# A change to a kernel

A Trainium2 kernel in Tile. Each change is traced through the code before it is run; then its result is given, and at the end why.

## The inputs

From the reference program:

~~~python
kernel_name = 'mk_gnn_preln_d1_gnn_r8_719f78'
~~~

The reference program's inputs, by name, type and shape:

~~~text
x: float32 [12500, 128]
src: int32 [212500]
dst: int32 [212500]
edge_attr_128: float32 [212500, 128]
edge_weight1: float32 [212500, 1]
L0_gnn_Wq: float32 [128, 128]
L0_gnn_bq: float32 [128]
L0_gnn_Wk: float32 [128, 128]
L0_gnn_bk: float32 [128]
L0_gnn_Wv: float32 [128, 128]
L0_gnn_bv: float32 [128]
L0_gnn_Wo: float32 [128, 128]
L0_gnn_bo: float32 [128]
L0_gnn_lam: float32 []
~~~

## The kernel

This version passes the check below. Parts that the changes do not touch are left out, as marked.

~~~python
from contextlib import ExitStack
import concourse.bass as bass
import concourse.tile as tile
from concourse import mybir
from concourse._compat import with_exitstack
F32 = mybir.dt.float32
BF = mybir.dt.bfloat16
I32 = mybir.dt.int32
AF = mybir.ActivationFunctionType
ALU = mybir.AluOpType
AX = mybir.AxisListType
PSUM = bass.MemoryType.PSUM
DRAM = bass.MemoryType.DRAM
# ... lines 14 to 20 left out
def general_path(ctx: ExitStack, tc: tile.TileContext, x, src, dst, edge_attr,
                              edge_weight, Wq, bq, Wk, bk, Wv, bv, Wo, bo, lam, out):
    nc = tc.nc
    N, F = x.shape
    E = src.shape[0]
    P = 128
    NH = -(-N // P)
    NREST = N - (NH - 1) * P
    NPART, NFIN = 14, 7
# ... lines 30 to 38 left out
    R = 32
    LOG, ATT, DST = 24, 24, 25
    consts = ctx.enter_context(tc.tile_pool(name="consts", bufs=1))
    dram = ctx.enter_context(tc.tile_pool(name="dram", bufs=1, space=DRAM))
# ... lines 43 to 49 left out
    ident_b = consts.tile([P, P], BF, name="ident_b")
    nc.vector.tensor_copy(ident_b, ident)
    ident_hi = consts.tile([P, P], BF, name="ident_hi")
    nc.vector.tensor_scalar(ident_hi, ident, float(P), None, op0=ALU.mult)
    earlier = consts.tile([P, P], F32, name="earlier")
    nc.vector.tensor_scalar(earlier, jp, 0.0, None, op0=ALU.is_lt)
    later = consts.tile([P, P], F32, name="later")
    nc.vector.tensor_scalar(later, jp, 0.0, None, op0=ALU.is_gt)
    slots = consts.tile([P, P], BF, name="slots")
# ... lines 59 to 69 left out
    def node_rows(t, lo, hi):
        return t[lo * P:hi * P, :].rearrange("(h p) f -> p h f", p=P)
    nc.vector.memset(x_sb[:, NH - 1, :], 0.0)
    for lo in range(0, NH, NPART):
        hi = min(lo + NPART, NH - 1)
        nc.sync.dma_start(x_sb[:, lo:hi, :], node_rows(x, lo, hi))
# ... lines 76 to 87 left out
    with tc.tile_pool(name="wload", bufs=2) as wload, \
            tc.tile_pool(name="wps", bufs=2, space=PSUM) as wps:
        for w, to in ((Wq, wqv[:, 0, :]), (Wv, wqv[:, 1, :]), (Wk, wk), (Wo, wo)):
# ... lines 91 to 95 left out
    edges = tc.alloc_tile_pool(name="edges", bufs=1)
# ... lines 97 to 103 left out
    lo_b = edges.tile([P, J + 1], BF, name="lo_b")
    hi_b = edges.tile([P, J + 1], BF, name="hi_b")
    with tc.tile_pool(name="prep", bufs=1) as prep:
# ... lines 107 to 126 left out
    def one_hots(pool, j, nb, p):
        oh_lo = pool.tile([P, B, P], BF, name="oh_lo")
        oh_hi = pool.tile([P, B, NH], BF, name="oh_hi")
# ... lines 130 to 135 left out
    with tc.tile_pool(name="node", bufs=2) as node, \
            tc.tile_pool(name="node_ps", bufs=2, space=PSUM) as node_ps, \
            tc.tile_pool(name="hist", bufs=4) as hist, \
            tc.tile_pool(name="hist_ps", bufs=1, space=PSUM) as hist_ps:
        for lo in range(0, NH, NPART):
            mean = node.tile([P, NPART, 2], F32, name="mean")
            inv = node.tile([P, NPART, 1], F32, name="inv")
            for i in range(NPART):
                stats = node.tile([P, 6], F32, name="stats", bufs=4)
                nc.vector.bn_stats(stats, x_sb[:, lo + i, :])
                nc.vector.bn_aggr(mean[:, i, :], stats)
            nc.scalar.activation(inv, mean[:, :, 1:2], AF.Sqrt, bias=eps)
            nc.vector.reciprocal(inv, inv)
            q_sb = node.tile([P, NPART, F], F32, name="q_sb")
            for i in range(NPART):
                h = node.tile([P, F], F32, name="h", bufs=3)
                nc.vector.tensor_scalar(h, x_sb[:, lo + i, :], mean[:, i, 0:1], inv[:, i, :],
                                        op0=ALU.subtract, op1=ALU.mult)
                h_ps = node_ps.tile([P, P], F32, name="h_ps")
                nc.tensor.transpose(h_ps, h, ident)
                hT = node.tile([P, P], F32, name="hT", bufs=3)
# ... lines 157 to 172 left out
        upto = hist.tile([P, NH], F32, name="upto", bufs=1)
        nc.vector.tensor_tensor_scan(upto, degree, zeros, 0.0, op0=ALU.add, op1=ALU.add)
        before_ps = hist_ps.tile([P, 1], F32, name="before_ps")
        nc.tensor.matmul(before_ps, later, upto[:, NH - 1:NH], start=True, stop=True)
        before = hist.tile([P, 1], F32, name="before", bufs=1)
        nc.vector.tensor_copy(before, before_ps)
        nc.vector.tensor_scalar(end, upto, before, None, op0=ALU.add)
# ... lines 180 to 192 left out
    with tc.tile_pool(name="work", bufs=3) as work, \
            tc.tile_pool(name="tables", bufs=3) as tables, \
            tc.tile_pool(name="edge_ps", bufs=1, space=PSUM) as edge_ps:
        whole = edge_attr[:J * P, :].rearrange("(p j) f -> p j f", p=P)
        table = start
        for j, nb, p in groups:
# ... lines 199 to 204 left out
            for b in range(nb):
                for i, idx in ((0, src_i), (1, dst_i)):
                    nc.gpsimd.indirect_dma_start(
                        out=qq[:p, b, i, :], out_offset=None, in_=q_table,
                        in_offset=bass.IndirectOffsetOnAxis(ap=idx[:p, j + b:j + b + 1], axis=0))
            oh_lo, oh_hi = one_hots(work, j, nb, p)
            loT_ps = edge_ps.tile([P, B, P], BF, name="loT_ps")
# ... lines 212 to 226 left out
            for b in range(nb):
# ... lines 228 to 231 left out
                nc.vector.scalar_tensor_tensor(same[:p, :p], same_ps[:p, b, :p],
                                               dst_f[:p, j + b:j + b + 1], earlier[:p, :p],
                                               op0=ALU.is_equal, op1=ALU.mult,
                                               accum_out=at[:p, 0, b:b + 1])
            for b in range(nb):
                own = work.tile([P, NH], F32, name="own", bufs=2)
                nc.vector.scalar_tensor_tensor(own[:p], slots[:p, :NH], hi_b[:p, j + b:j + b + 1],
                                               first_ps[:p, b, :], op0=ALU.is_equal, op1=ALU.mult,
# ... lines 240 to 257 left out
            nc.vector.tensor_reduce(line[:p, :nb, :LOG],
                                    prod[:p, :nb].rearrange("p b i (h d) -> p b (i h) d", d=DIM),
                                    AX.X, ALU.add)
# ... lines 261 to 263 left out
            for b in range(nb):
                put = nc.gpsimd.indirect_dma_start(
                    out=ordered, out_offset=bass.IndirectOffsetOnAxis(ap=row[:p, b:b + 1], axis=0),
# ... lines 267 to 270 left out
    W = 512
# ... lines 272 to 274 left out
    with tc.tile_pool(name="scan", bufs=2) as scan, \
            tc.tile_pool(name="scan_ps", bufs=2, space=PSUM) as scan_ps, \
            tc.tile_pool(name="back_ps", bufs=2, space=PSUM) as back_ps:
        last_d, last_m, last_den, last_num = None, None, None, None
        for s in range(NS):
            ls = scan.tile([P, 4, C, R], F32, name="ls", bufs=3)
            nc.sync.dma_start(ls.rearrange("p g c r -> p g (c r)"), lists[s])
            for c0 in range(0, C, NB):
# ... lines 283 to 310 left out
                nc.vector.tensor_tensor_scan(m[:, 1:], far, l_ps, m[:, 0:1], op0=ALU.add, op1=ALU.max)
                fall = scan.tile([P, W], F32, name="fall")
                nc.gpsimd.tensor_tensor(fall, m[:, :W], far, op=ALU.add)
# ... lines 314 to 323 left out
                nc.vector.tensor_tensor_scan(den, keep, e, 0.0 if last_den is None else last_den,
                                             op0=ALU.mult, op1=ALU.add)
                nc.vector.tensor_tensor_scan(num, keep, ew, 0.0 if last_num is None else last_num,
                                             op0=ALU.mult, op1=ALU.add)
# ... lines 328 to 338 left out
    with tc.tile_pool(name="ends", bufs=1) as ends, \
            tc.tile_pool(name="fin", bufs=2) as fin, \
            tc.tile_pool(name="fin_ps", bufs=2, space=PSUM) as fin_ps:
# ... lines 342 to 346 left out
        for g in range(4):
# ... lines 348 to 352 left out
            nc.vector.scalar_tensor_tensor(spot[:, g, :], e_g, -1.0, valid[:, g, :], op0=ALU.add,
                                           op1=ALU.mult)
        nc.vector.tensor_scalar(pen, valid, -1.0, FAR, op0=ALU.add, op1=ALU.mult)
        rows = to_rows(ends, spot, [P, 4, NH], "rows")
        for lo in range(0, NH, NFIN):
            st = fin.tile([P, NFIN, 4, 3 * R], F32, name="st", bufs=3)
            for i in range(NFIN):
                for g in range(4):
                    nc.gpsimd.indirect_dma_start(
                        out=st[:, i, g, :], out_offset=None, in_=states,
                        in_offset=bass.IndirectOffsetOnAxis(ap=rows[:, g, lo + i:lo + i + 1], axis=0))
            part = slice(lo, lo + NFIN)
            top = fin.tile([P, NFIN, LOG], F32, name="top")
            for g in range(4):
                m_g = st[:, :, g, 0:LOG]
# ... lines 368 to 374 left out
            for g in range(4):
                w_g = fin.tile([P, NFIN, LOG], F32, name="w_g")
                nc.vector.tensor_sub(w_g, st[:, :, g, 0:LOG], top)
                nc.scalar.activation(w_g, w_g, AF.Exp, scale=SCALE)
                for i in range(2):
                    part_g = st[:, :, g, (i + 1) * R:(i + 1) * R + LOG]
# ... lines 381 to 399 left out
            for i in range(0, NFIN, B):
# ... lines 401 to 412 left out
                nc.vector.scalar_tensor_tensor(o[:, :nb], o[:, :nb], SLOPE, o[:, :nb], op0=ALU.mult,
                                               op1=ALU.max)
                nc.vector.tensor_add(y[:, i:i + nb], o[:, :nb], x_sb[:, lo + i:lo + i + nb, :])
            hi = min(lo + NFIN, NH - 1)
            nc.sync.dma_start(node_rows(out, lo, hi), y[:, :hi - lo, :])
# ... lines 418 to 420 left out
def ordered_path(ctx: ExitStack, tc: tile.TileContext, flag, x, src, dst, edge_attr, edge_weight,
                 Wq, bq, Wk, bk, Wv, bv, Wo, bo, lam, out):
    nc = tc.nc
    N, F = x.shape
    E = src.shape[0]
    P = 128
    NI = -(-N // P)
    NP = P * NI
    BE, JN = 512, 4
    NB = -(-E // BE)
    S = 5
    T = (NB + S - 1) // S
    G = T - 1
# ... lines 434 to 438 left out
    W = 42
    K3 = 3 * W
    H3 = 3 * HEADS
    R = S * H3
    HEAD = 64
    NU, CU = NI // 2, 7
    CH = 2 * CU
    UN = 2 * P
    LAST = N // 2 - (NU - 1) * P
    assert NI % 2 == 0 and NU % CU == 0 and N % 2 == 0 and 96 <= LAST < P
# ... lines 449 to 454 left out
        of = parts_of(u)
        t = -(-(UN * (u + 1) + NEAR - START * of[0]) // RATE)
        return t + 2 if len(of) == 1 and t < T else None
    dram = ctx.enter_context(tc.tile_pool(name="dram", bufs=1, space=DRAM))
    q_table = dram.tile([NP, F], F32, name="q_table")
    q3_table = dram.tile([3 * NP, F], BF, name="q3_table")
    rel_d = dram.tile([NB, BE], BF, name="rel_d")
    far_d = dram.tile([NB * BE + JN], BF, name="far_d")
    sums = [dram.tile([NP, 2, 2 * H3], F32, name=f"sums{i}") for i in range(S)]
    pinned = {}
    def pin(inst):
        engine = str(inst.ins.engine)
        if engine in pinned:
            tc.add_manual_dep(inst.ins, pinned[engine], mybir.DependencyInfo(
                mybir.DependencyClass.NoSync, mybir.DependencyReason.DATA), reason="in order")
        pinned[engine] = inst.ins.name
        return inst
    consts = ctx.enter_context(tc.tile_pool(name="consts", bufs=1))
# ... lines 473 to 475 left out
    pin(nc.vector.tensor_scalar(ident, jp, 0.0, None, op0=ALU.is_equal))
# ... lines 477 to 485 left out
    nc.vector.tensor_reduce(third, threes, AX.X, ALU.add)
    before = consts.tile([P, 1], F32, name="before")
    nc.vector.tensor_scalar(before, third, -1.0, None, op0=ALU.mult)
    ones3 = consts.tile([3, P], BF, name="ones3")
    nc.vector.memset(ones3, 1.0)
    wq, wv, wk, wo = [consts.tile([P, F], F32, name=n) for n in ("wq", "wv", "wk", "wo")]
    b3 = consts.tile([3, 3, F], BF, name="b3")
    bv3, bk3, bo3 = [b3[:, i, None, :].to_broadcast([3, JN, F]) for i in range(3)]
    bq_all = consts.tile([P, F], F32, name="bq_all")
    inv = consts.tile([P, NI], F32, name="inv")
    shift = consts.tile([P, NI], F32, name="shift")
    blank = jp.bitcast(F32)[:, :2 * 2 * H3]
    nc.vector.memset(blank, 0.0)
    src_i = consts.tile([P, NB, JN], I32, name="src_i")
    att_t = consts.tile([P, NB, JN], F32, name="att_t")
    K4 = 1 + S * JN
    shows = consts.tile([K4, JN, S, W], BF, name="shows")
    ends_t = [consts.tile([K4, P], BF, name=f"ends_t{i}") for i in range(2)]
    for to in ends_t:
        nc.vector.memset(to[0:1, :], 1.0)
    bases = consts.tile([1, T, S], I32, name="bases")
    tops = consts.tile([1, T, S], I32, name="tops")
    heads = consts.tile([1, T, S], I32, name="heads")
    LOOK, QQ = 12, 19
    end = S * G
    edges = ctx.enter_context(ExitStack())
    gath = edges.enter_context(tc.tile_pool(name="gath", bufs=QQ))
    load = edges.enter_context(tc.tile_pool(name="load", bufs=2))
    def rows_in(to, t, q):
        top, cut = (RW - 1) * RC, 96
        pin(q.dma_start(to[0:cut, :], t[:cut * RC].rearrange("(r c) -> r c", c=RC)))
        pin(q.dma_start(to[cut:RW - 1, :], t[cut * RC:top].rearrange("(r c) -> r c", c=RC)))
        pin(q.dma_start(to[RW - 1:RW, :E - top], t[None, top:E]))
    qqs, st, eas, behind, base_v = {}, {}, {}, {}, {}
    def block_rows(t):
        lo = t if t < G else t - 1
        return lo, slice(0, S * G) if t < G else slice(1, S * G + 1)
    def fetch(t):
        if t >= T:
            return
        at, part = block_rows(t)
        relb = None
        if t < G:
            relb = load.tile([K3, S, BE], BF, name="relb")
            pin(nc.sync.dma_start(relb, rel_d[part].rearrange("(s b) e -> s b e", b=G)
                                  [None, :, at, :].to_broadcast([K3, S, BE])))
        far = load.tile([R, BE + 1], BF, name="far", bufs=4)
        lo = t * BE
        of = bass.AP(far_d.tensor, far_d.offset + lo, [[G * BE, S], [0, H3], [1, BE + 1]])
        pin(nc.sync.dma_start(far, of))
        _, base_v[t] = nc.values_load_multi_w_load_instructions(
# ... lines 537 to 548 stand in the diff
            pin(nc.sync.dma_start(
                ea, edge_attr[:end * BE, :].rearrange("(s b p j) f -> p s b (j f)", s=S, b=G, p=P)
                [:, :, t, :]))
    def gather(g):
        if g < end:
            qq = gath.tile([P, JN, F], F32, name="qq")
            for j in range(JN):
                rows = pin(nc.gpsimd.indirect_dma_start(
                    out=qq[:, j, :], out_offset=None, in_=q_table,
                    in_offset=bass.IndirectOffsetOnAxis(
                        ap=src_i[:, g % S * G + g // S, j:j + 1], axis=0)))
                if (g - LOOK, j) in behind:
                    tc.add_manual_dep(rows.ins, behind[g - LOOK, j], mybir.DependencyInfo(
                        mybir.DependencyClass.Sync, mybir.DependencyReason.SCHED_ONLY),
                        reason="close behind the products")
            qqs[g] = qq
    few = {}
    def fetch_few():
        few["i"] = consts.tile([EL, 2], I32, name="few_i")
        for i, t in enumerate((src, dst)):
            pin(nc.sync.dma_start(few["i"][:, i:i + 1], t[end * BE:, None]))
    def gather_few():
        rows = gath.tile([P, JN, F], F32, name="qq")[:EL]
        few["q"], few["ea"] = rows[:, 0:2, :], rows[:, 2, :]
        pin(nc.sync.dma_start(few["ea"], edge_attr[end * BE:, :]))
        for i in range(2):
            pin(nc.gpsimd.indirect_dma_start(
                out=few["q"][:, i, :], out_offset=None, in_=q_table,
                in_offset=bass.IndirectOffsetOnAxis(ap=few["i"][:, i:i + 1], axis=0)))
    def units(t, lo, n, c):
        return t[lo * 2 * P:(lo + n) * 2 * P, :].rearrange("(u p k) c -> p u (k c)", p=P, k=2)
    def nodes_in(to, lo, n, q):
        to = to.rearrange("p (u k) f -> p u (k f)", k=2)
        full = min(lo + n, NU - 1) - lo
        if full < n:
            nc.gpsimd.memset(to[96:, full:, :], 0.0)
            pin(q.dma_start(to[:LAST, full, :],
                            x[(NU - 1) * 2 * P:, :].rearrange("(p k) f -> p (k f)", k=2)))
        pin(q.dma_start(to[:, :full, :], units(x, lo, full, F)))
    with tc.tile_pool(name="prep", bufs=1) as prep, \
            tc.tile_pool(name="node", bufs=2) as node, \
            tc.tile_pool(name="prep_ps", bufs=2, space=PSUM) as prep_ps, \
            tc.tile_pool(name="node_ps", bufs=3, space=PSUM) as node_ps:
        lam_sb = prep.tile([RW, 1], F32, name="lam_sb")
        pin(nc.sync.dma_start(lam_sb, lam[None, :].to_broadcast([RW, 1])))
        w_in = prep.tile([P, 4, F], F32, name="w_in")
        pin(nc.sync.dma_start(w_in[:, 0, :], Wq))
# ... lines 596 to 602 left out
        xq = prep.tile([P, NI, F], F32, name="xq")
        LOADS = [0, 2, 4] + list(range(CU, NU + 1, CU))
        for lo, hi in zip(LOADS, LOADS[1:]):
            nodes_in(xq[:, 2 * lo:2 * hi, :], lo, hi - lo, nc.sync)
# ... lines 607 to 637 left out
        def show():
# ... lines 639 to 641 left out
            nc.vector.tensor_scalar(shows, of, 0.0, -1.0, op0=ALU.is_equal, op1=ALU.mult)
# ... lines 643 to 646 left out
        def turn_edges(of, to, which=range(RB)):
# ... lines 648 to 657 left out
        def of_tile():
            return prep.tile([P, RC], BF, name="of", bufs=2)[:RW]
        def edges_0():
# ... lines 661 to 663 left out
            turn_edges(src_f, src_i, [a])
        def edges_1():
            turn_src(3)
            step = got["step"] = prep.tile([RW, RC + 1], F32, name="step", tag="step")
            pin(nc.gpsimd.tensor_sub(step, dst_f[:, 1:], dst_f[:, :RC + 1]))
        def edges_1a():
            turn_src(0)
        def edges_1b():
            turn_src(1)
        def edges_1c():
            turn_src(2)
        def edges_2():
            turn_edges(weight, att_t, (0, 1))
        def edges_2b():
            turn_edges(weight, att_t, (2, 3))
        def edges_3():
            of = got["cuts"] = of_tile()
            pin(nc.gpsimd.tensor_scalar(of, got["step"][:, :RC], 0.0, -FAR, op0=ALU.is_gt, op1=ALU.mult))
            base_c = prep.tile([RW, RB], F32, name="base_c")
            pin(nc.vector.tensor_copy(base_c, dst_f[:, 1:RC + 1:BE]))
            for a in range(RB):
                part = rel[:, a * BE:(a + 1) * BE]
                pin(nc.vector.tensor_scalar(part, part, base_c[:, a:a + 1], 1.0, op0=ALU.subtract,
                                            op1=ALU.add))
            rel_b = got["rel_b"] = of_tile().rearrange("r (a e) -> r a e", a=RB)
            pin(nc.gpsimd.tensor_copy(rel_b.rearrange("r a (j p) -> r a j p", j=JN),
                                      rel.rearrange("r (a p j) -> r a j p", a=RB, j=JN)))
        def edges_4():
            pin(nc.sync.dma_start(far_d[:NB * BE].rearrange("(r c) -> r c", c=RC), got["cuts"]))
            pin(nc.sync.dma_start(far_d[None, NB * BE:], got["cuts"][0:1, 0:JN]))
            pin(nc.sync.dma_start(rel_d.rearrange("(r a) e -> r a e", a=RB), got["rel_b"]))
        def edges_5():
            bad = got["bad"] = prep.tile([RW, 1], F32, name="bad")
            pin(nc.vector.tensor_reduce(bad, got["step"][:, :RC], AX.X, ALU.min))
        def turn_w(i, to):
            w_ps = prep_ps.tile([P, F], F32, name="t_ps")
            pin(nc.tensor.transpose(w_ps, w_in[:, i, :], ident))
            pin(nc.scalar.copy(to, w_ps))
        def turn_ws():
            for i, to in ((1, wv), (2, wk), (3, wo)):
                turn_w(i, to)
        def biases():
            terms = prep.tile([1, 3, 3, F], BF, name="terms", tag="terms")
            rest = prep.tile([1, 3, F], F32, name="rest")
            pin(nc.vector.tensor_copy(terms[:, 0], b_row))
            pin(nc.vector.tensor_sub(rest, b_row, terms[:, 0]))
            pin(nc.vector.tensor_copy(terms[:, 1], rest))
# ... lines 711 to 731 stand in the diff
            pin(nc.scalar.activation(of, sq, AF.Sqrt, bias=eps, scale=1.0 / F))
            pin(nc.vector.reciprocal(of, of))
            pin(nc.vector.scalar_tensor_tensor(shift[:, lo:hi], total, -0.5, of, op0=ALU.mult,
                                               op1=ALU.mult))
        GN = -(-NI // JN)
        hTs = {}
        def tiles_of(g):
# ... lines 739 to 750 stand in the diff
            for b, i in enumerate(tiles_of(g)):
                pin(nc.tensor.transpose(h_ps[:, b, :], xq[:, i, :], ident))
            hT = hTs[g] = node.tile([P, JN, P], F32, name="hT", bufs=2)
            pin(nc.scalar.activation(hT[:, :n], h_ps[:, :n], AF.Relu))
        def nodes_q(g):
            n = len(tiles_of(g))
            q_ps = node_ps.tile([P, JN, F], F32, name="q_ps")
            for b in range(n):
                pin(nc.tensor.matmul(q_ps[:, b, :], hTs[g][:, b, :], wq, start=(b == 0),
                                     stop=(b == n - 1)))
            q = xq[:, g * JN:g * JN + n, :]
            pin(nc.vector.tensor_add(q, q_ps[:, :n], bq_all[:, None, :].to_broadcast([P, n, F])))
            pin(nc.sync.dma_start(units(q_table, g * 2, n // 2, F),
                                  q.rearrange("p (u k) f -> p u (k f)", k=2)))
            del hTs[g]
        q3s = {}
        def terms_q(g):
            if g < GN:
                n = len(tiles_of(g))
                q = xq[:, g * JN:g * JN + n, :]
                q3 = node.tile([P, JN, 3, F], BF, name="q3", bufs=4)
                q3 = q3s[g] = q3[:, :n]
                pin(nc.scalar.copy(q3[:, :, 0, :], q))
                pin(nc.vector.tensor_sub(q, q, q3[:, :, 0, :]))
            if g > 0:
                n = len(tiles_of(g - 1))
                q = xq[:, (g - 1) * JN:(g - 1) * JN + n, :]
                q3 = q3s.pop(g - 1)
                pin(nc.scalar.copy(q3[:, :, 1, :], q))
                pin(nc.vector.tensor_sub(q3[:, :, 2, :], q, q3[:, :, 1, :]))
                lo = (g - 1) * JN * P
# ... lines 782 to 800 stand in the diff
            if 0 <= g + 1 < GN:
# ... lines 802 to 809 stand in the diff
                fetch_edges(0)
                fetch_few()
        for g in range(LOOK):
            gather(g)
        gather_few()
        edges_4()
        for g in range(GN + 1):
            terms_q(g)
            if g == 3:
                fetch(0)
            if g == 2:
                edges_5()
        bad = got["bad"]
        found = prep.tile([1, 8], F32, name="found")
        bad_ps = prep_ps.tile([1, P], F32, name="t_ps")
        pin(nc.tensor.transpose(bad_ps[:, :RW], bad, ident[:RW, :RW]))
        nc.vector.tensor_reduce(found[:, 0:1], bad_ps[:, :RW], AX.X, ALU.min)
        nc.vector.tensor_scalar(found[:, 0:1], found[:, 0:1], 0.0, None, op0=ALU.is_lt)
        base_f = prep.tile([1, T, S], F32, name="base_f", tag="terms")
        pin(nc.vector.tensor_copy(base_f, bases))
        top_f = tops.bitcast(F32)
        pin(nc.vector.tensor_copy(top_f, tops))
        head_f = heads.bitcast(F32)
        pin(nc.vector.tensor_copy(head_f, heads))
        nc.vector.tensor_sub(head_f[:, 1:], head_f[:, 1:], top_f[:, :T - 1])
        nc.vector.tensor_reduce(found[:, 6:7], head_f[:, 1:].rearrange("o t s -> o (t s)"), AX.X, ALU.min)
        nc.vector.tensor_scalar(found[:, 6:7], found[:, 6:7], 0.5, None, op0=ALU.is_lt)
        nc.vector.tensor_sub(top_f, top_f, base_f)
        nc.vector.tensor_reduce(found[:, 1:2], top_f.rearrange("o t s -> o (t s)"), AX.X, ALU.max)
        nc.vector.tensor_scalar(found[:, 1:2], found[:, 1:2], float(W) - 0.5, None, op0=ALU.is_gt)
        halo = prep.tile([1, 8], F32, name="halo")
        nc.vector.tensor_tensor(halo[:, 1:S], base_f[:, 0, 1:S], base_f[:, 1, 1:S], op=ALU.is_equal)
        nc.vector.tensor_reduce(found[:, 2:3], halo[:, 1:S], AX.X, ALU.max)
        nc.vector.tensor_sub(halo[:, 0:S - 2], base_f[:, 1, 2:S], base_f[:, 0, 1:S - 1])
        nc.vector.tensor_scalar(halo[:, 0:S - 2], halo[:, 0:S - 2], float(W) - 0.5, None, op0=ALU.is_lt)
        nc.vector.tensor_reduce(found[:, 3:4], halo[:, 0:S - 2], AX.X, ALU.max)
        far = top_f
        nc.vector.tensor_sub(far, base_f, due)
        nc.vector.tensor_reduce(found[:, 4:5], far, AX.XY, ALU.min)
        nc.vector.tensor_scalar(found[:, 4:5], found[:, 4:5], -float(NEAR), None, op0=ALU.is_lt)
        nc.vector.tensor_reduce(found[:, 5:6], far[:, 0:2], AX.XY, ALU.max)
        nc.vector.tensor_scalar(found[:, 5:6], found[:, 5:6], float(NEAR), None, op0=ALU.is_gt)
        nc.vector.tensor_reduce(found[:, 7:8], found[:, 0:7], AX.X, ALU.max)
        nc.vector.tensor_copy(flag, found[:, 7:8])
    fin = ctx.enter_context(tc.tile_pool(name="fin", bufs=2))
    def unit_in(to, u):
        to = to.rearrange("p k f -> p (k f)")
# ... lines 857 to 870 left out
    class Nodes:
# ... lines 872 to 875 left out
        def load_x(self, to=None):
# ... lines 877 to 879 left out
        def load_sums(self, to=None, more=None):
            self.ab = fin.tile([P, JN, 2, 2 * H3], F32, name="ab", bufs=3) if to is None else to
            for i, u in enumerate(self.of):
                both = slice(2 * i, 2 * i + 2)
                of = parts_of(u)
                def rows(s):
                    return (sums[s][u * UN:(u + 1) * UN].rearrange("(p k) i c -> p k (i c)", p=P))
                pin(nc.sync.dma_start(self.ab[:, both].rearrange("p k i c -> p k (i c)"), rows(of[0])))
                if len(of) > 1:
                    pin(nc.scalar.dma_start(more[:, both].rearrange("p k i c -> p k (i c)"), rows(of[1])))
        def normalize(self, lo, hi):
            if lo == 0 and self.h is None:
                self.h = fin.tile([P, JN, F], F32, name="h", bufs=4)
            for b in range(lo, min(hi, self.n)):
                n = 2 * self.of[b // 2] + b % 2
                pin(nc.scalar.activation(self.h[:, b, :], self.x[:, b, :], AF.Relu,
                                         bias=shift[:, n:n + 1], scale=inv[:, n:n + 1]))
        def scores(self):
            n = self.n
            score = self.score = fin.tile([P, JN, HEADS], F32, name="score")
            scores_of(self.ab[:, :n], score[:, :n])
# ... lines 901 to 940 left out
    for t in range(0, T - 1, 2):
        if len(todo) > 1 and todo[1][0] <= t:
            pairs[t] = Nodes([todo.pop(0)[1], todo.pop(0)[1]])
    rest = [u for _, u in todo] + [u for u in range(NU) if stored_at(u) is None]
    rest = [Nodes(rest[i:i + 2]) for i in range(0, len(rest), 2)]
    with tc.tile_pool(name="work", bufs=2) as work, \
            tc.tile_pool(name="scan", bufs=2) as scan, \
            tc.tile_pool(name="ps", bufs=1, space=PSUM) as ps:
        ks, eTs, qds, q_ps, ohs, lTs = {}, {}, {}, {}, {}, {}
        def one_hots(g):
            if g < end:
                oh = ohs[g] = work.tile([K3, BE], BF, name="oh", bufs=5)
                d = st[g // S]["relb"][:, g % S, :]
                pin(nc.scalar.activation(d, d, AF.Abs, bias=before[:K3]))
# ... lines 955 to 962 left out
        def project(g):
# ... lines 964 to 968 left out
            del eTs[g]
        def spread_q(g):
            s, d = g % S, st[g // S]
            qd_ps = q_ps[g] = ps.tile([P, JN, F], F32, name="qd_ps", bufs=2)
            for j in range(JN):
                pin(nc.tensor.matmul(qd_ps[:, j, :], ohs[g][:, j * P:(j + 1) * P],
                                     d["win"][:, s, :], start=(j == 0), stop=(j == JN - 1)))
            qds[g] = work.tile([P, JN, F], F32, name="qd")
            pin(nc.scalar.copy(qds[g], qd_ps))
            del ohs[g]
        def logits(g):
# ... lines 980 to 986 left out
            pin(nc.vector.tensor_reduce(lTs[t][:, :, s, :],
                                        prod.rearrange("p j i (h d) -> p j (i h) d", d=DIM), AX.X,
                                        ALU.add))
            del ks[g], qds[g], q_ps[g], qqs[g]
        last = {}
        ends_ab = scan.tile([P, len(rest) * JN, 2, 2 * H3], F32, name="ends_ab", bufs=1)
        for i in range(2):
            ends_t.append(scan.tile([K4, P], BF, name=f"ends_t{i + 2}", bufs=1))
# ... lines 995 to 999 left out
        def turn_logits(t):
# ... lines 1001 to 1004 left out
            st[t]["l"] = l_ps.rearrange("r p j -> r (p j)")
            if t == 0:
                l_few = scan.tile([R, HEAD], F32, name="l_few", bufs=1)
                pin(nc.scalar.copy(l_few, st[t]["l"][:, :HEAD]))
                pin(nc.sync.dma_start(l_end[:R - H3, :], l_few[H3:, :]))
        def logits_few():
# ... lines 1011 to 1022 left out
            pin(nc.vector.tensor_reduce(l, prod.rearrange("p i (h d) -> p (i h) d", d=DIM), AX.X,
                                        ALU.add))
# ... lines 1025 to 1029 left out
        def scan_on(t):
            d = st[t]
            n = BE if t < G else HEAD
            u = d["u"] = scan.tile([R, BE], F32, name="u", bufs=3)
            pin(nc.vector.tensor_tensor_scan(u[:, :n], d["far"][:, :n], d["l"] if t < G else l_end,
                                             last.get("u", -FAR), op0=ALU.add, op1=ALU.max))
            last["u"] = u[:, BE - 1:]
            if t > 0:
                head = st[t - 1]["head"] = scan.tile([R, HEAD], F32, name="head")
                pin(nc.vector.tensor_tensor_scan(head[:, ::-1], d["far"][:, HEAD:0:-1],
                                                 u[:, HEAD - 1::-1], -FAR, op0=ALU.add, op1=ALU.max))
        def scan_back(t):
            d = st[t]
            if t < G:
                m = d["m"] = scan.tile([R, BE], F32, name="m")
                pin(nc.vector.tensor_tensor_scan(m[:, ::-1], d["far"][:, BE:0:-1], d["u"][:, ::-1],
                                                 d["head"][:, 0:1], op0=ALU.add, op1=ALU.max))
            else:
                head = st[t - 1]["head"]
                m = d["m"] = scan.tile([R, HEAD], F32, name="m_end", bufs=1)
                pin(nc.vector.tensor_sub(m, head, l_end))
        def turn_max(t):
            d = st[t]
            n, width = (P, BE) if t < G else (HEAD // JN, HEAD)
            m_ps = d["mT"] = small([P, JN, R], "m_ps")
            for j in range(JN):
                pin(nc.tensor.transpose(m_ps[:n, j, :], d["m"][:, j:width:JN], ident[:R, :R]))
        def powers(t):
            d = st[t]
            back = d["back"] = work.tile([P, JN, S, 2, H3], F32, name="back")
            mT = d["mT"].rearrange("p j (s c) -> p j s c", s=S)
            if t < G:
                e = back[:, :, :, 0, :]
                pin(nc.vector.tensor_sub(e, lTs[t], mT))
                pin(nc.scalar.activation(e, e, AF.Exp, scale=SCALE))
                del lTs[t]
            else:
                n = HEAD // JN
                pin(nc.scalar.activation(back[:n, :, :, 0, :], mT[:n], AF.Exp, scale=-SCALE))
        def weigh_powers(t):
            at, part = block_rows(t)
            att = att_t[:, part, :].rearrange("p (s b) j -> p j s b", b=G)[:, :, :, at:at + 1]
            back = st[t]["back"]
            n = P if t < G else HEAD // JN
            pin(nc.vector.tensor_mul(back[:n, :, :, 1, :], back[:n, :, :, 0, :],
                                     att[:n].to_broadcast([n, JN, S, H3])))
        def select(t):
            at, part = block_rows(t)
            ends = ends_t[t % 2 if t < G - 1 else t - G + 3]
            pin(nc.sync.dma_start(ends[1:, :], rel_d[part].rearrange("(s b) (j p) -> s b j p", b=G, j=JN)
                                  [:, at, :, :]))
        def show_ends(t):
            sel = st[t]["sel"] = work.tile([P, JN, S, W], F32, name="sel", bufs=3)
            for i in range(0, JN, 2):
                d = small([P, 2, S, W], "d_ps")
                pin(nc.tensor.matmul(d.rearrange("p j s w -> p (j s w)"), ends_t[t % 2 if t < G - 1 else t - G + 3],
                                     shows[:, i:i + 2].rearrange("k j s w -> k (j s w)"),
                                     start=True, stop=True))
                pin(nc.scalar.activation(sel[:, i:i + 2], d, AF.Abs))
            pin(nc.scalar.activation(sel, sel, AF.Relu, bias=1.0, scale=-1.0))
        trios = [(0, (0, 1, 2)), (S - 3, (1, 2))]
        def to_rows(t):
            d = st[t]
            n = P if t < G else HEAD // JN
            w_ps = small([3 * W, 2, 3, 2 * H3], "w_ps")
            for i, (lo, _) in enumerate(trios):
                for j in range(JN):
                    pin(nc.tensor.matmul(w_ps[:, i].rearrange("p s c -> p (s c)"),
                                         d["sel"][:n, j, lo:lo + 3, :].rearrange("p s w -> p (s w)"),
                                         d["back"][:n, j, lo:lo + 3].rearrange("p s i c -> p (s i c)"),
                                         start=(i == 0 and j == 0), stop=(i == 1 and j == JN - 1)))
# ... lines 1101 to 1119 stand in the diff
                new.project_v(small([P, JN, F], "node_ps"))
            if old and t % 2 == 0 and s == 4:
                old.project_o(small([P, JN, F], "node_ps"))
        def nodes_between(t, s):
# ... lines 1124 to 1136 stand in the diff
                new.weigh(new.held)
            if old and even and s == (1 if t < T else 2):
                old.turn(small([P, JN, P], "node_ps"))
            if old and even and s == 4:
                old.add_x(nc.vector)
            if old and not even and s == 0:
                old.store()
        starts = (0, 1, 3, 4, 6)
        assert len(rest) <= len(starts)
        late, turned = {}, {2: (0, 1), 5: (2, 3), 7: (4,)}
        def halves(n=2):
            return [gath.tile([P, JN, F], F32, name="qq") for _ in range(n)]
        def begin_rest(at):
            if at in turned:
                late.update(zip(turned[at], halves(len(turned[at]))))
            for r, (of, begin) in enumerate(zip(rest, starts)):
                if at == begin:
                    to, of.h = halves()
                    of.load_x(to)
                if at == begin + 2:
                    of.normalize(0, 4)
                if at == begin + 3:
                    of.hT = late[r]
                    of.turn(small([P, JN, P], "node_ps"))
            if at == LOOK - 1:
                for of in rest:
                    of.more = None
                    if any(len(parts_of(u)) > 1 for u in of.of):
                        more = gath.tile([P, JN, F], F32, name="qq").rearrange("p j f -> p (j f)")
                        of.more = more[:, :of.n * 4 * H3].rearrange(
                            "p (k i c) -> p k i c", k=of.n, i=2)
                        pin(nc.gpsimd.memset(of.more, 0.0))
        def hold(of, name):
            of.held = ps.tile([P, JN, F], F32, name=name, bufs=1 if name == "eT_ps" else 2)
            of.product(of.held, bv3, wv)
        products = str(mybir.EngineType.PE)
        fetch_rows(0)
        fetch(1)
        fetch_rows(1)
        one_hots(0)
        turn(0)
        spread_q(0)
        project(0)
        turn(1)
        one_hots(1)
        one_hots(2)
        for g in range(end):
            s, t = g % S, g // S
            nodes_before(t, s)
            gather(g + LOOK)
            if s == 0:
                fetch_edges(t + 1)
            if g + 1 < end:
                spread_q(g + 1)
                behind[g + 1, 0] = pinned[products]
                project(g + 1)
                behind[g + 1, 1] = pinned[products]
            if g + 2 < end:
                turn(g + 2)
                behind[g + 1, 2] = pinned[products]
            logits(g)
            one_hots(g + 3)
            if s == 0:
                if t > 0:
                    turn_logits(t - 1)
                    scan_on(t - 1)
                later(select, t - 2)
            elif s == 1:
                later(scan_back, t - 2)
                if t == 1:
                    logits_few()
            elif s == 2:
                later(turn_max, t - 2)
                later(powers, t - 2)
            elif s == 3:
# ... lines 1212 to 1221 stand in the diff
                elif s == 4:
                    for i in (G - 2, G - 1, G):
                        show_ends(i)
            behind[g + 1, 3] = pinned[products]
            nodes_between(t, s)
            begin_rest(g - (end - LOOK))
            if g < S:
                of = [u for u in range(NU) if g in parts_of(u)]
                pin(nc.scalar.dma_start(
                    sums[g][of[0] * UN:(of[0] + len(of)) * UN].rearrange(
                        "(n p) i c -> p n (i c)", p=P),
# ... lines 1233 to 1239 stand in the diff
        last_pair.project_v(ps.tile([P, JN, F], F32, name="k_ps", bufs=2))
        scan_back(G - 2)
        turn_max(G - 2)
        scan_on(G)
        scan_back(G - 1)
        turn_max(G - 1)
        scan_back(G)
        turn_max(G)
        for t in (G - 2, G - 1, G):
            powers(t)
        for t in (G - 2, G - 1, G):
            weigh_powers(t)
        last_pair.weigh(last_pair.held)
        for t in (G - 2, G - 1, G):
            to_rows(t)
            put_rows(t)
        for r, of in enumerate(rest):
            of.load_sums(ends_ab[:, r * JN:r * JN + of.n], of.more)
        for r, name in ((1, "k_ps"), (2, "qd_ps"), (3, "qd_ps"), (4, "k_ps")):
            hold(rest[r], name)
        last_pair.turn(small([P, JN, P], "node_ps"))
        last_pair.project_o(small([P, JN, F], "node_ps"))
        last_pair.add_x(nc.vector)
        last_pair.store()
        ab = ends_ab[:, :sum(of.n for of in rest)]
        for r, of in enumerate(rest):
            if of.more is not None:
                some = ends_ab[:, r * JN:r * JN + of.n]
                pin(nc.vector.tensor_add(some, some, of.more))
        score = scan.tile([P, len(rest) * JN, HEADS], F32, name="end_score", bufs=1)
        scores_of(ab, score[:, :ab.shape[1]])
        for r, of in enumerate(rest):
            of.score = score[:, r * JN:(r + 1) * JN]
        for r in range(len(rest) + 2):
            if r < len(rest):
                rest[r].weigh(rest[r].held)
            if 0 <= r - 1 < len(rest):
                rest[r - 1].turn(small([P, JN, P], "node_ps"))
            if 0 <= r - 2:
                rest[r - 2].project_o(small([P, JN, F], "node_ps"))
                rest[r - 2].add_x(nc.vector)
                rest[r - 2].store()
@with_exitstack
def kernel_body(ctx: ExitStack, tc: tile.TileContext, x, src, dst, edge_attr,
                              edge_weight, Wq, bq, Wk, bk, Wv, bv, Wo, bo, lam, out):
    nc = tc.nc
    given = (x, src, dst, edge_attr, edge_weight, Wq, bq, Wk, bk, Wv, bv, Wo, bo, lam, out)
# ... lines 1287 to 1295 left out
def kernel(**inputs):
# ... lines 1297 to 1303 left out
    for name in _INS:
        a = _np.ascontiguousarray(inputs[name])
        arrays[f"in_{name}_dram"] = a
        args.append(nc.dram_tensor(f"in_{name}_dram", a.shape, _mybir.dt.from_np(a.dtype), kind="ExternalInput").ap())
    for i, (shape, dtype) in enumerate(_OUTS):
        dt = _mybir.dt.from_np(_np.dtype(dtype))
        args.append(nc.dram_tensor(f"out_{i}_dram", shape, dt, kind="ExternalOutput").ap())
# ... lines 1311 to 1315 left out
~~~

## The check

Each version is built for the chip and then run in the instruction-level simulator with its race detector on. The run must end, and the outputs must be finite and agree with the reference within bounds. A version can fail by a data race, a semaphore race, a deadlock, NaN or inf, wrong values, a read of memory that it has not written, or a refusal by the build. The simulator fills memory that was never written with NaN and refuses most reads of bytes that still belong to an earlier tile. Tile gives a tile its slot at its first write; tiles of one tag take their slots in the order in which the code first writes them, while other ready work may be reordered; a deadlock over slots is found when the kernel is built.

## Change 1, to the kernel above

~~~diff
--- before.py
+++ after.py
@@ -537,12 +537,14 @@
             bases[0:1, t, 0:S], engines=[mybir.EngineType.SP], min_val=0, max_val=N - 1,
             skip_runtime_bounds_check_because="the indices of nodes are below N")
         st[t] = dict(relb=relb, far=far)
-    def fetch_rows(t):
+    def fetch_rows(t, of=range(S)):
         if t >= G:
             return
-        win = st[t]["win"] = load.tile([K3, S, F], BF, name="win")
-        for s in range(S):
-            pin(nc.sync.dma_start(win[:, s, :], q3_table[bass.ds(base_v[t][s] * 3, K3), :]))
+        if 0 in of:
+            st[t]["win"] = load.tile([K3, S, F], BF, name="win")
+        for s in of:
+            pin(nc.sync.dma_start(st[t]["win"][:, s, :],
+                                  q3_table[bass.ds(base_v[t][s] * 3, K3), :]))
     def fetch_edges(t):
         if t < G:
             ea = eas[t] = load.tile([P, S, JN * F], F32, name="ea")
@@ -711,21 +713,32 @@
             pin(nc.vector.tensor_sub(terms[:, 2], rest, terms[:, 1]))
             for i in range(3):
                 pin(nc.sync.dma_start(b3[i:i + 1], terms[:, i]))
-        def statistics(lo, hi):
+        parts = [(0, 4), (4, 8)] + [(lo, min(lo + 8, NI)) for lo in range(8, NI, 8)]
+        waiting = [(lo, hi, i) for lo, hi in parts for i in range(lo, hi)]
+        measured, now = [], {}
+        def measure(n):
+            for lo, hi, i in waiting[:n]:
+                if i == lo:
+                    now["stats"] = node.tile([P, 8, 6], F32, name="stats", bufs=2)
+                pin(nc.vector.bn_stats(now["stats"][:, i - lo, :], xq[:, i, :]))
+                if i == hi - 1:
+                    measured.append(sum_up(lo, hi, now["stats"][:, :hi - lo]))
+            del waiting[:n]
+        def sum_up(lo, hi, stats):
             n = hi - lo
-            stats = node.tile([P, CH, 6], F32, name="stats", bufs=2)[:, :n]
-            for i in range(n):
-                pin(nc.vector.bn_stats(stats[:, i, :], xq[:, lo + i, :]))
-            sums2 = node.tile([P, 2, CH], F32, name="sums2", bufs=4)[:, :, :n]
+            sums2 = node.tile([P, 2, 8], F32, name="sums2", bufs=5)[:, :, :n]
             total, sq = sums2[:, 0], sums2[:, 1]
-            apart = node.tile([P, CH], F32, name="apart", bufs=1)[:, :n]
-            of = nc.vector if lo < 2 * CU else nc.gpsimd
-            pin(of.tensor_add(total, stats[:, :, 1], stats[:, :, 4]))
+            apart = node.tile([P, 8], F32, name="apart", bufs=2)[:, :n]
+            of = nc.vector if lo < 16 else nc.gpsimd
             pin(of.tensor_sub(apart, stats[:, :, 1], stats[:, :, 4]))
             pin(of.tensor_add(sq, stats[:, :, 2], stats[:, :, 5]))
-            pin(of.tensor_mul(apart, apart, apart))
-            pin(of.tensor_scalar(apart, apart, F / 4.0, None, op0=ALU.mult))
+            if lo < 16:
+                pin(of.scalar_tensor_tensor(apart, apart, F / 4.0, apart, op0=ALU.mult, op1=ALU.mult))
+            else:
+                pin(of.tensor_mul(apart, apart, apart))
+                pin(of.tensor_scalar(apart, apart, F / 4.0, None, op0=ALU.mult))
             pin(of.tensor_add(sq, sq, apart))
+            pin(of.tensor_add(total, stats[:, :, 1], stats[:, :, 4]))
             return lo, hi, total, sq
         def scale(lo, hi, total, sq):
             of = inv[:, lo:hi]
@@ -739,12 +752,14 @@
             return range(g * JN, min(NI, (g + 1) * JN))
         def rectify(g):
             for i in tiles_of(g):
-                if i % 4 < 2:
+                aside = nc.gpsimd if 3 <= g < 12 and i % 4 == 3 else \
+                    nc.vector if g >= 12 and i % 4 > 1 else None
+                if aside:
+                    pin(aside.tensor_scalar(xq[:, i, :], xq[:, i, :], inv[:, i:i + 1],
+                                            shift[:, i:i + 1], op0=ALU.mult, op1=ALU.add))
+                else:
                     pin(nc.scalar.activation(xq[:, i, :], xq[:, i, :], AF.Identity,
                                              bias=shift[:, i:i + 1], scale=inv[:, i:i + 1]))
-                else:
-                    pin(nc.vector.tensor_scalar(xq[:, i, :], xq[:, i, :], inv[:, i:i + 1],
-                                                shift[:, i:i + 1], op0=ALU.mult, op1=ALU.add))
         def turn_h(g):
             n = len(tiles_of(g))
             h_ps = node_ps.tile([P, JN, P], F32, name="h_ps")
@@ -782,19 +797,14 @@
                 pin(nc.sync.dma_start(
                     q3_table[3 * lo:3 * (lo + n * P), :].rearrange("(u p k) f -> p u (k f)", p=P, k=6),
                     q3.rearrange("p (u k) t f -> p u (k t f)", k=2)))
-        side = {4: turn_ws, 5: edges_0, 6: biases, 8: edges_1a, 9: edges_1b, 10: edges_1c, 11: edges_1,
-                13: edges_2, 14: edges_2b, 16: edges_3}
+        side = {4: turn_ws, 7: biases, 9: edges_0, 11: edges_1a, 12: edges_1b, 13: edges_1c, 14: edges_1,
+                15: edges_2, 16: edges_2b, 17: edges_3}
         turn_w(0, wq)
-        parts = [(2 * lo, 2 * hi) for lo, hi in zip(LOADS, LOADS[1:])]
-        measured = []
-        def measure(upto):
-            while parts and parts[0][0] < (upto + 1) * JN:
-                measured.append(statistics(*parts.pop(0)))
         def ready(upto):
             while measured and measured[0][0] < (upto + 1) * JN:
                 scale(*measured.pop(0))
-        measure(1)
-        ready(1)
+        measure(8)
+        ready(0)
         for g in range(-2, GN):
             if g + 2 < GN:
                 rectify(g + 2)
@@ -802,8 +812,8 @@
                 turn_h(g + 1)
             if g >= 0:
                 nodes_q(g)
-            ready(g + 4)
-            measure(g + 6 + min(max(g, 0), 6))
+            ready(g + 3)
+            measure(6)
             if g in side:
                 side[g]()
             if g == 9:
@@ -1101,19 +1111,22 @@
             rows = work.tile([3 * W, 2, 3, 2 * H3], F32, name="rows")
             pin(nc.scalar.copy(rows, w_ps))
             d["rows"] = rows
-        def put_rows(t):
+        def put_rows(t, of=range(S)):
             for i, (lo, own) in enumerate(trios):
                 for k in own:
                     s = lo + k
+                    if s not in of:
+                        continue
                     first = 1 if t == 0 and s > 0 else 0
                     upto = 1 if t == T - 1 and s < S - 1 else W
                     pin(nc.sync.dma_start(
                         sums[s][first:NP][bass.ds(base_v[t][s], upto - first), t % 2, :],
                         st[t]["rows"][k * W + first:k * W + upto, i, k, :]))
-            del st[t], base_v[t]
-        def later(f, t):
+            if S - 1 in of:
+                del st[t], base_v[t]
+        def later(f, t, *more):
             if 0 <= t < T:
-                f(t)
+                f(t, *more)
         def nodes_before(t, s):
             new, old = pairs.get(t - t % 2), pairs.get(t - t % 2 - 2)
             if new and t % 2 == 1 and s == 4:
@@ -1124,13 +1137,14 @@
             new, old = pairs.get(t - t % 2), pairs.get(t - t % 2 - 2)
             even = t % 2 == 0
             if new and even and s == 0:
-                new.load_sums()
                 new.load_x()
             if new and even and s == 2:
                 new.normalize(0, 2)
+            if new and even and s == 3:
+                new.load_sums()
+                new.normalize(2, 4)
+            if new and not even and s == 0:
                 new.scores()
-            if new and even and s == 3:
-                new.normalize(2, 4)
             if new and not even and s == 1:
                 new.turn(small([P, JN, P], "node_ps"))
             if new and not even and s == 4:
@@ -1212,10 +1226,12 @@
                 later(show_ends, t - 2)
                 later(weigh_powers, t - 2)
                 fetch(t + 2)
-                fetch_rows(t + 2)
             else:
                 later(to_rows, t - 2)
-                later(put_rows, t - 2)
+            ahead, k = (t + 2, s - 3) if s > 2 else (t + 1, s + 2)
+            if ahead > 1:
+                fetch_rows(ahead, [k])
+            later(put_rows, t - 2 if s == 4 else t - 3, [(s + 1) % S])
             if t == G - 1:
                 if 0 < s < 4:
                     select(G - 3 + s)
@@ -1233,7 +1249,9 @@
                     blank[:, None, :].to_broadcast([P, 2 * len(of), 2 * 2 * H3])))
         leaving, last_pair = pairs[G - 3], pairs[G - 1]
         leaving.store()
+        put_rows(G - 3, range(1, S))
         turn_logits(G - 1)
+        last_pair.scores()
         last_pair.turn(small([P, JN, P], "node_ps"))
         scan_on(G - 1)
         hold(rest[0], "eT_ps")
~~~

### Trace

1. Hunks in order.
 - (a) `fetch_rows(t, of)`: `win` (load pool, 2 slots) is filled part by part.
 - (b) `statistics` becomes `measure(n)` and `sum_up`. The parts are (0,4), (4,8), (8,16), …; `stats` has 2 slots, `sums2` 5, `apart` 2. A vector `scalar_tensor_tensor` is added.
 - (c) `rectify`: GpSimd, Vector or Scalar by g and i%4, on `xq`, `inv`, `shift`.
 - (d) The `side` table moves. The startup becomes `measure(8)`, `ready(0)`.
 - (e) The loop calls `ready(g + 3)`, `measure(6)`.
 - (f) `put_rows(t, of)` is split; `later` takes extra arguments.
 - (g) `load_sums` moves to s==3 and `scores` to the next odd t.
 - (h) The main loop has one fetch and one put per s.
 - (i) The tail gets the remaining puts and `last_pair.scores()`.

2. Hunk (a) with (h). At s=3, `ahead, k = (t+2, 0)` and the tile call is made. At s=4 k=1; in the next t, s=0,1,2 give `(t+1, s+2)`, k=2,3,4. All five parts arrive by s=2, and the first use is `spread_q(g+1)` at s=4 for part 0 of the next t. The `if ahead > 1` guard skips t=0, s=0..2, where `fetch_rows(1)` already ran. `fetch(t+2)` precedes it at s=3, so `base_v` exists. For the slot: `win[t+2]` takes the slot of `win[t]`, whose last reader is `spread_q` of part 4, issued at s=3 before the fetch. Closed by `spread_q(g + 1)` standing above the `s` branches.

3. Hunk (f) with (h). At t, s=4: `to_rows(t-2)`, then part 0 of t-2. At s=0..3 of the next t, `t - 3` with `[(s+1)%S]` gives parts 1,2,3,4, and part 4 deletes `st`. The `rows` tile has two slots in `work`, and the next `to_rows` is at s=4, after the last put. At the end, g=end-1 puts part 0 of G-3, and the tail `put_rows(G - 3, range(1, S))` puts the others before later `rows` are made. Each window goes out once. The trip t=G-1 puts G-4 parts 1..4, so nothing is skipped.

4. Register life: `base_v` of t-3 now lives until s=3, beside t+2. That is up to one more group of SP values. The Trainium skill does not say what the limit is, and no printed line gives it; this stays a small risk.

5. Hunk (g). Do the sums arrive before `load_sums`? Part 4 of t-3 is put at s=3, above `nodes_between(t, s)`, where `load_sums` now stands. Parts 0..3 went earlier. Previously all parts of t-2 were put at s=4, before the s=0 load of the following t. The new load is three steps later, matching the delay of the puts. Closed by the order of `later(put_rows, …)` and `nodes_between`. `scores` at odd s=0 follows and precedes `weigh`, as far as the printed lines show. For `last_pair` = `pairs[G-1]`, `scores()` comes in the tail before `last_pair.weigh`.

6. Hunk (b), operands. `scalar_tensor_tensor(apart, apart, F/4, apart)` runs on Vector with fp32 SBUF throughout, giving (a·F/4)·a, the same value as before. The GpSimd branch keeps mul and scalar. `sums2` is 2·8 fp32 and `stats` 8·6, against the earlier widths of 14, so no growth of note. `stats` part by part: `now["stats"]` of (8,16) is read by `sum_up` at i=15, and the next part's tile is made at i=16. Two slots hold.

7. Hunk (c), operands. GpSimd `tensor_scalar` on SBUF `xq` with [P,1] scalars touches no PSUM. Which tiles are rectified? All of `tiles_of(g)`, each through one of two branches. The scalars `inv[:, i:i+1]` and `shift[:, i:i+1]` must have been written by `scale`. Who writes them, and when?

8. Run (d) and (e) by hand. `waiting` holds tiles 0,1,2,… tagged with their part.
 - Startup: `measure(8)` covers tiles 0..7. i=3 appends (0,4) and i=7 appends (4,8). `ready(0)` scales parts with lo < 4, which is (0,4) only.
 - g=-2: `rectify(0)`, tiles 0..3, columns written. `ready(1)`: 4 < 8, so (4,8) is scaled. `measure(6)`: tiles 8..13, nothing appended, as part (8,16) ends at 15.
 - g=-1: `rectify(1)`, tiles 4..7, fine. `turn_h(0)`. `ready(2)`: the bound is lo < 12, but `measured` is empty, so nothing is scaled. `measure(6)`: tiles 14..19; i=15 appends (8,16).
 - g=0: the first call is `rectify(2)`, tiles 8..11, reading `inv[:, 8:9]` and so on. `scale(8, 16, …)` runs only in `ready(3)` below it.

9. Can anything cover that read? `inv = consts.tile([P, NI], F32, name="inv")` and `shift` come fresh from `consts`. The printed writers are in `scale` (`of = inv[:, lo:hi]`, the Sqrt activation, the reciprocal and the `shift[:, lo:hi]` write). The printed loop body in hunk (e) shows `rectify(g + 2)` first, then `turn_h`, `nodes_q`, `ready`. In the old code, `ready(g + 4)` and the longer `measure` kept a part ahead. Could the scheduler help by running `scale` first? No: dependencies follow program order, so `scale` on these columns becomes a write after the read. On ACT, `pin` also chains the `Identity` before the later Sqrt. Left-out lines 607 to 637 might hold an initial write, but nothing printed shows one. Even then the values would be unnormalised, hence wrong.

10. Later trips. g=0: `ready(3)` scales (8,16); `measure(6)` covers 20..25 and appends (16,24). g=1: `rectify(3)`, tiles 12..15, fine; `ready(4)`: 16 < 20 scales it. g=2: `rectify(4)`, tiles 16..19, fine; at g=1 `measure` reached 31 and appended (24,32), so `ready(5)` at g=2 does not yet need it (24 < 24 is false) and g=3's `ready(6)` scales it before `rectify(6)` at g=4. Only the trip g=0 is short.

11. Consequence. The columns 8..11 of `inv` and `shift` hold the NaN fill at `rectify(2)`, because the consts slot has no earlier tile. The ACT `Identity` computes scale·x + bias, so `xq` tiles 8..11 become NaN. They pass `turn_h(2)`, `nodes_q(2)`, `q_table` and the gathers into the logits.

12. Weighing. The windows and puts close, and the register count is only a possibility. The short lead in `measure` and `ready` is certain on every schedule and comes early. The source is a never-written column of a tile already given its slot, and it would show as NaN on the way; a report as a never-written read is the near alternative. Forecast: the run fails with NaN from `rectify(2)`.

Verdict before the run: it produces NaN or inf (chance of passing: 4 in 100).

### Result

The version read memory that it had not written, or went out of bounds.

~~~text
RuntimeError: Attempt to read data for sbuf tensor shift_97 (id: 22) accessed memory that's uninitialized
~~~

## Trying a fix

Step 8 found it: `shift_97` is the `shift` tile, whose columns 8 to 11 are the bias of `rectify(2)` at g=0. Part (8, 16) joins `measured` at g=-1, just after `ready(2)`. Measuring before scaling closes that gap, with startup still at `measure(8)`.

~~~diff
--- before.py
+++ after.py
@@ -813,6 +813,6 @@
             if g >= 0:
                 nodes_q(g)
+            measure(6)
             ready(g + 3)
-            measure(6)
             if g in side:
                 side[g]()
~~~

At g=-1 `measure(6)` ends part (8, 16) and `ready(2)` scales it before `rectify(2)`. In trip g, 26 + 6g tiles are measured, enough for every later part. The new risk is `sums2`: with NI = 98, at most five parts wait unscaled, within five slots. The build already accepted the registers. A fault hidden in the later split puts or fetches remains possible, but their order closes on the printed lines. Chance of passing: 88 in 100.

The patched version passed the check.

The run confirms that no unwritten read is refused any more on the paths it executed and that five `sums2` slots suffice; the patched version was not run on a chip. The swap cures the fault and keeps every part of the change. It gives up only having `scale` issued before the same trip's `bn_stats`. Starting with `measure(12)` would also finish part (8, 16) at g=-2. No run tested the put and fetch hunks alone.

## Why change 1 failed

The deciding rule comes from the code: `scale` must stand before the `rectify` that uses its columns, because a later write is ordered after the read and cannot supply it.

Before the change, `measure(g + 6 + min(max(g, 0), 6))` measured the part that starts at tile 8 at g = -2, and `ready(g + 4)` scaled it at g = -1.

By the code, a chip would be harmed too: tiles 8 to 11 would be scaled and shifted by leftover SBUF bytes (not run).

The trace in hindsight. The place and cause were right, but the way of failing was not: the trace forecast "the run fails with NaN from `rectify(2)`", while the simulator refused the read of `shift` itself, which step 12 had named as the near alternative. Step 8 decided it, and its counts hold on recounting.

Step 5 is false in "matching the delay of the puts": the load does move three steps, but the last put moves from s = 4 to s = 3 of the next t, which is four steps. Its order still closes the question.

Step 9 left lines 607 to 637 open; the message settles that they do not write the columns of `shift` that are read. Step 4 guessed at registers; the patched version leaves that code alone and passed, so that doubt closes for the build and simulator.

To carry over. When a software-pipelined prologue is recut into fixed batches, list for each early trip which part is complete when the scaling call looks for it, and compare that with all the tiles the next trip reads.
